# A change to a kernel

A Trainium2 kernel in raw Bass. Each change is traced through the code before it is run; then its result is given, and at the end why.

## The inputs

From the reference program:

~~~python
kernel_name = 'mk_gnn_preln_d2_gnn_r32_a3cde5'
~~~

The reference program's inputs, by name, type and shape:

~~~text
x: float32 [3125, 128]
src: int32 [100000]
dst: int32 [100000]
edge_weight: float32 [100000]
L0_gnn_ln1_g: float32 [128]
L0_gnn_ln1_b: float32 [128]
L0_gnn_W_head: float32 [128, 128]
L0_gnn_W_tail: float32 [128, 128]
L0_gnn_W_ent: float32 [128, 128]
L0_gnn_attn: float32 [1, 8, 16]
L0_gnn_ln2_g: float32 [128]
L0_gnn_ln2_b: float32 [128]
L0_gnn_W_ff1: float32 [512, 128]
L0_gnn_b_ff1: float32 [512]
L0_gnn_W_ff2: float32 [128, 512]
L0_gnn_b_ff2: float32 [128]
L1_gnn_W0: float32 [128, 128]
L1_gnn_b0: float32 [128]
L1_gnn_W1: float32 [128, 128]
L1_gnn_b1: float32 [128]
L1_gnn_W2: float32 [128, 128]
L1_gnn_b2: float32 [128]
~~~

## The kernel

This version passes the check below. Parts that the changes do not touch are left out, as marked.

~~~python
from contextlib import ExitStack
import concourse.bass as bass
from concourse import mybir
F32 = mybir.dt.float32
BF16 = mybir.dt.bfloat16
I32 = mybir.dt.int32
ALU = mybir.AluOpType
ACT = mybir.ActivationFunctionType
AX = mybir.AxisListType
P = 128
N_NODES = 3125
N_EDGES = 100000
F = 128
BN = 125
NB = N_NODES // BN
HEADS, HD = 8, 16
D_FF = 4 * F
FFC = D_FF // P
HOPS, ALPHA, SLOPE, EPS = 5, 0.15, 0.2, 1e-5
LAYERS = 3
TILES = -(-N_EDGES // P)
CHUNKS = 16
ITEM_COUNT = N_EDGES // P + NB
G = 4
SLOTS = 4
PER_ITER = G * SLOTS
ITEMS = -(-ITEM_COUNT // PER_ITER) * PER_ITER
ITERS = ITEMS // PER_ITER
GROUPS = ITERS * SLOTS
# ... lines 30 to 32 left out
KB = -(-ITEMS // P)
BANK = 512
BPB = BANK // F
BANKS = -(-NB // BPB)
BIG = 1e30
EVEN = BN // 16 * 16
EVEN_TILES = TILES // 16 * 16
PAD_ITEMS = ITEMS - ITEM_COUNT
FULL_ITERS = ITERS - PAD_ITEMS
# ... lines 42 to 44 left out
WN = 5
# ... lines 46 to 48 left out
BG = 4
BSLOTS = SLOTS // 2
BUILD_HOPS = HOPS - 1
KW = -(-WIN_ITEM_COUNT // P)
WIN_ITEMS = KW * P
BUILD_ITERS = WIN_ITEMS // (BUILD_HOPS * BSLOTS * BG)
CELL = NB * WN
# ... lines 56 to 66 left out
PROJ = [(q // 2 * BANKS + q % 2 * BPB, min(NB, q // 2 * BANKS + (BPB if q % 2 == 0 else BANKS))) for q in range(7)]
assert PROJ[0][0] == 0 and PROJ[-1][1] == NB and all(p[1] == q[0] for p, q in zip(PROJ, PROJ[1:])) and 2 * BPB - 1 == BANKS
SCANS = 4
EXP_PARTS = 3
RADIX_BITS = 6
RADIX = 1 << RADIX_BITS
# ... lines 73 to 79 stand in the diff
    return k * BPB, min(NB, (k + 1) * BPB)
PARTS = ((0, (BANKS + 1) // 2), ((BANKS + 1) // 2, BANKS))
def part_buckets(part):
    return part[0] * BPB, min(NB, part[1] * BPB)
def gnn_stack(nc, a, out):
    ctx = ExitStack()
    with ctx:
        def sb(name, shape, dt=F32):
            return ctx.enter_context(nc.sbuf_tensor(name, shape, dt))
        def sem(name):
            return ctx.enter_context(nc.semaphore(name))
        def dram(name, shape, dt=F32):
            return nc.dram_tensor(name, shape, dt, kind="Internal").ap()
        tab_he = dram("tab_he", (P * NB, 2 * F))
        edge_fe = dram("edge_fe", (P, ITEMS, F))
        tab_f = dram("tab_f", (P * NB, F))
        FIELDS = ("src", "dst", "edge_weight")
        srt = dram("sorted", (TILES, len(FIELDS), P), I32)
        plain = [dram("sorted_" + n, (TILES, P), I32) for n in FIELDS]
        packed = [dram(f"packed{k}", (TILES * P, 4)) for k in range(SORT_PASSES)]
# ... lines 100 to 105 stand in the diff
        ps = ctx.enter_context(nc.psum_tensor("ps", [P, 8 * BANK], F32))
        def bank(k, n=BANK):
            return ps[:, k * BANK:k * BANK + n]
# ... lines 109 to 114 left out
        ex_it = sb("ex_it", [P, ITEMS, HEADS])
# ... lines 116 to 150 left out
        item_b = sb("item_b", [P, KB], I32)
        ge = sb("ge", [P, KB, NB])
        grp_i = sb("grp_i", [P, 2, GB * G], I32)
        grp_f = sb("grp_f", [P, 2, GB * G])
        grp_hot = sb("grp_hot", [P, GB * G, NB])
        ends = sb("ends", [P, 4])
# ... lines 157 to 162 stand in the diff
        assert L == ITEMS * HEADS
        KEY_MAIN = L - P
# ... lines 165 to 172 left out
        x_sb, na, nb_pad = node
        nb_ = nb_pad[:, 0:NB]
        turned_flat = part(NB * BN)
        hT = turned_flat
        hot_t = turned_flat[0:BN, 0:2 * G * P].rearrange("p (s g e) -> p s g e", s=2, g=G)
# ... lines 178 to 183 stand in the diff
        hot_b = hot_flat[:, 0:SLOTS * G * BN // 2].bitcast(BF16).rearrange("p (s f g) -> p s f g", s=SLOTS, g=G)
        iota_g = hT[:, 0:BN * G // 2].bitcast(BF16).rearrange("p (f g) -> p f g", g=G)
        dloc_b = hT[:, BN * G // 2:BN * G // 2 + KB * P // 2].bitcast(BF16)
        item_deg = ex_it[:].rearrange("p i h -> p (i h)")[:, 0:GB * BN * G].rearrange("p (k n g) -> p k n g", k=GB, g=G)
        dst_all = ga_flat[:, 0:TILES].bitcast(I32)
# ... lines 189 to 192 left out
        row_i = [row_all[:, :, n * P:(n + 1) * P] for n in range(2)]
        row_w = U[:, 0:3 * KB * P].rearrange("p (k n) -> p k n", k=KB)[:, :, 2 * P:3 * P]
        row_f = [ga_flat[:, TILES + k * KB * P:TILES + (k + 1) * KB * P].rearrange("p (k e) -> p k e", e=P) for k in range(3)]
        row_b = nb_.rearrange("p b f -> p (b f)")[:, 0:KB * P].rearrange("p (k e) -> p k e", e=P)
# ... lines 197 to 239 left out
        ex_flat = ex_it[:].rearrange("p i h -> p (i h)")
        ring = [ex_flat[:, 0:wide], ex_flat[:, wide:2 * wide], fe_a[:].rearrange("p b f -> p (b f)")[:, 0:wide],
                x_sb.rearrange("p b f -> p (b f)")[:, 0:wide], ga_flat[:, 0:wide]]
        def cells_of(u):
# ... lines 244 to 249 stand in the diff
        win_rows_in = sem("win_rows_in")
        win_rows_ready = sem("win_rows_ready")
# ... lines 252 to 260 left out
        acc_ready = sem("acc_ready")
        acc_out = [sem(f"acc_out{u}") for u in range(BSLOTS)]
# ... lines 263 to 277 left out
        masks_set = sem("masks_set")
# ... lines 279 to 283 left out
        rows_ready = sem("rows_ready")
# ... lines 285 to 321 left out
        got = [sem(f"got{k}") for k in range(SLOTS)]
        got_first = [sem(f"got_first{k}") for k in range(SLOTS)]
        got_second = [sem(f"got_second{k}") for k in range(SLOTS)]
# ... lines 325 to 329 left out
        sums_out = sem("sums_out")
        gcn_done = sem("gcn_done")
        msgs_ready = sem("msgs_ready")
        groups_done = sem("groups_done")
# ... lines 334 to 361 left out
        x_again = sem("x_again")
        x_used = sem("x_used")
        y_out = sem("y_out")
        def staged_before(s):
            return GROUPS + AHEAD + (s - 1) * GROUPS
        def got_at(s, r, k, r0):
            each = G if s == 0 else G - 2
# ... lines 369 to 380 stand in the diff
            return GROUPS + 1 + 2 * s * GROUPS
        def item_of(r, k, ahead=0):
            return r * PER_ITER + (k + ahead) * G
        def win_item(s, r, u, j=0):
            return r * (BSLOTS * BG) + ((s - 1) * BUILD_ITERS * BSLOTS * BG + u * BG + j)
        def steps_before(s):
            return (s - 1) * BUILD_ITERS * BSLOTS
# ... lines 388 to 402 left out
        def nodes_of(table):
            return table.rearrange("(b p) f -> p b f", p=BN)
# ... lines 405 to 409 left out
        def _(sp):
# ... lines 411 to 435 left out
            sp.sem_inc(edges_sorted, 1)
# ... lines 437 to 441 left out
            sp.wait_ge(rows_ready, 2)
            steps = P // CHUNKS
# ... lines 444 to 453 stand in the diff
                    sp.dma_start(win_d.rearrange("(k p) -> p k", p=P), win_f[:, 0, :],
# ... lines 455 to 459 left out
                with sp.Fori(r0, r1) as r:
                    for k in range(SLOTS):
# ... lines 462 to 467 stand in the diff
            with sp.Fori(0, ITERS) as r:
                for k in range(SLOTS):
                    sp.wait_ge(groups_done, r * SLOTS + (k + 1))
                    sp.dma_start(ga[:, k], edge_fe[:, bass.ds(item_of(r, k), G), :]).then_inc(loaded[k], 16)
            for u in range(BSLOTS):
                sp.sem_inc(acc_out[u], 16 * BG)
            sp.wait_ge(targets_ready, 1)
            for n in range(HOPS):
                if n:
                    with sp.Fori(0, BUILD_ITERS) as r:
                        for u in range(BSLOTS):
# ... lines 479 to 481 left out
                            sp.wait_ge(acc_ready, r * BSLOTS + (steps_before(n) + u + 2))
# ... lines 483 to 485 left out
                if n < HOPS - 1:
                    b0, b1 = part_buckets(PARTS[0])
                    sp.wait_ge(sums_out, n * BANKS + PARTS[0][1])
                    sp.dma_start(rows_of(tab_f)[:, b0:b1], na[:, b0:b1]).then_inc(table_out, 16)
            for u in range(BSLOTS):
                sp.wait_ge(acc_out[u], 16 * BG * (BUILD_HOPS * BUILD_ITERS + 1))
# ... lines 492 to 499 left out
            for u in range(RING):
                if u == 3:
                    sp.wait_ge(dinv_out, 16)
                    sp.dma_start(dinv_row, dinv_d.partition_broadcast(P)).then_inc(dinv_in, 16)
                    sp.wait_ge(x_used, 1)
                if u == 4:
                    sp.wait_ge(ff2_done, BANKS)
# ... lines 507 to 518 left out
            for k in range(BANKS):
                b0, b1 = bank_buckets(k)
                sp.wait_ge(next_out, (LAYERS - 1) * NB + b1)
                sp.dma_start(nodes_of(out)[:, b0:b1], na[0:BN, b0:b1]).then_inc(y_out, 16)
            sp.wait_ge(y_out, 16 * BANKS)
            sp.wait_ge(table_out, 16 * (2 + TABLES * len(PARTS)))
        @block.gpsimd
        def _(pool):
            pool.memset(ident[:], 0.0).then_inc(masks_set, 1)
            pool.wait_ge(masks_set, 1)
            pool.affine_select(out=ident[:], in_=ident[:], compare_op=ALU.not_equal, fill=1.0, base=0,
                               pattern=[[-1, P]], channel_multiplier=1).then_inc(masks_set, 1)
            pool.iota(iota_p[:], pattern=[[1, P]], base=0, channel_multiplier=0,
                      allow_small_or_imprecise_dtypes=True).then_inc(masks_set, 1)
            pool.iota(item_t[:], pattern=[[P, KB]], base=0, channel_multiplier=1).then_inc(masks_set, 1)
            pool.iota(thr[:, 0, :], pattern=[[1, NB + 1]], base=1, channel_multiplier=0,
# ... lines 535 to 540 stand in the diff
                      base=G * (P - 1), channel_multiplier=-G).then_inc(masks_set, 1)
            pool.memset(slide[:], 0.0).then_inc(masks_set, 1)
            pool.wait_ge(masks_set, MASKS)
# ... lines 544 to 548 left out
            with pool.If(pool.value_load(disorder[0:1, 0:1], min_val=0, max_val=TILES * P) != 0):
# ... lines 550 to 553 left out
                pool.affine_select(out=s_lower, in_=s_lower, compare_op=ALU.is_gt, fill=0.0, base=0,
                                   pattern=[[1, P]], channel_multiplier=-1).then_inc(sort_masks, 1)
                for n in range(SORT_PASSES):
                    with pool.Fori(0, TILES) as r:
                        pool.wait_ge(sort_ranked, r + (n * TILES + 1))
                        pool.sem_inc(sort_begun, 1)
# ... lines 560 to 565 left out
            for k in range(KB):
                pool.indirect_dma_start(row_all[:, k, :], None, tiles,
                                        bass.IndirectOffsetOnAxis(ap=item_t[:, k:k + 1], axis=0)).then_inc(rows_in, 16)
            def gather_pass(before, table, to, r0=0, r1=ITERS):
                with pool.Fori(r0, r1) as r:
# ... lines 571 to 577 stand in the diff
                                bass.IndirectOffsetOnAxis(ap=stage[:, k, j:j + 1], axis=0)).then_inc(landed[k], 16)
            pool.wait_ge(table_out, 2 * 16)
            gather_pass(0, tab_he, ga_wide, 0, WIN_GATHER_AT)
            pool.wait_ge(win_known, 1)
            for k in range(KW):
                pool.indirect_dma_start(win_all[:, k, :].bitcast(I32), None, tiles,
                                        bass.IndirectOffsetOnAxis(ap=win_t[:, k:k + 1], axis=0)).then_inc(win_rows_in, 16)
# ... lines 585 to 603 left out
            chain(g.tensor_tensor(of_steps[1], of_steps[0], spares, ALU.subtract))
            chain(g.tensor_tensor(wrow[0:1, :-1], win_same[0:1, 1:], wtmp[:, :-1], ALU.mult))
            chain(g.tensor_copy(wrow[0:1, WIN_ITEMS - 1:], wtmp[:, WIN_ITEMS - 1:]))
            chain(g.tensor_tensor(wtmp, wtmp, wrow[0:1], ALU.subtract))
            chain(g.tensor_tensor(of_steps[1], of_steps[1], spares, ALU.add))
# ... lines 609 to 616 stand in the diff
                c0, c1 = part_buckets(part)
                act.wait_ge(var_ready, n)
                nc.scalar.activation(stat[0:BN, 2, c0:c1], stat[0:BN, 1, c0:c1], ACT.Sqrt).then_inc(std_ready, 1)
            def turn_out(n, part):
                for k in range(*part):
                    b0, b1 = bank_buckets(k)
                    act.wait_ge(turned, n * BANKS + k + 1)
                    nc.scalar.copy(hT[:, b0 * BN:b1 * BN], bank(k, (b1 - b0) * BN)).then_inc(turned_out, 1)
            def stage_group(r, k, ahead=0):
                to = (k + ahead) % SLOTS
                nc.scalar.copy(stage[:, to, :], src_it[:, bass.ds(item_of(r, k, ahead), G)]).then_inc(staged, 1)
            def stage_pass(s):
                with act.Fori(0, ITERS) as r:
# ... lines 630 to 635 stand in the diff
            loads += [(ff1_raw[:], a["L0_gnn_W_ff1"].rearrange("(c p) f -> p c f", p=P)),
                      (ff2_raw[:], a["L0_gnn_W_ff2"]),
# ... lines 638 to 648 left out
            for n, part_ in enumerate(PARTS):
                std(2 + n, part_)
                turn_out(0, part_)
                if n == 0:
# ... lines 653 to 658 stand in the diff
                    nc.scalar.copy(to[0:BN, b0:b1, :], proj_view(q, col)).then_inc(proj_out, 1)
            act.wait_ge(src_ready, 1)
# ... lines 661 to 663 left out
            nc.scalar.copy(item_deg.rearrange("p k n g -> p k (n g)"), ps[:, 0:GB * BANK].rearrange(
# ... lines 665 to 681 left out
            for r0, r1 in cut(WIN_TURN_AT, *range(KEY_LOAD_AT, KEY_LOAD_AT + 5), ITERS):
                if r0 == KEY_LOAD_AT:
                    act.wait_ge(key_out, 16 * (P // CHUNKS))
                    act.wait_ge(win_out, 64)
                if KEY_LOAD_AT <= r0 < KEY_LOAD_AT + 4:
                    for c in range((r0 - KEY_LOAD_AT) * KEY_PER_ITER, (r0 - KEY_LOAD_AT + 1) * KEY_PER_ITER):
                        own = item_key_d[c].rearrange("r e -> (r e)")
                        act.dma_start(key[c * HEADS:(c + 1) * HEADS, :],
                                      own[0:KEY_MAIN].partition_broadcast(HEADS)).then_inc(key_in, 16)
                        act.dma_start(key_last[c * HEADS:(c + 1) * HEADS, :],
                                      own[KEY_MAIN:L].partition_broadcast(HEADS)).then_inc(key_in, 16)
# ... lines 693 to 695 left out
            for n in range(-(-CI // BPB)):
                j0, j1 = n * BPB, min(CI, (n + 1) * BPB)
                act.wait_ge(score_turned, n + 1)
                nc.scalar.copy(e_sc[:, j0 * P:j1 * P], bank(n % BANKS, (j1 - j0) * P)).then_inc(score_out, 1)
# ... lines 700 to 708 left out
            for n in range(EXP_PARTS):
                act.wait_ge(shifted, EXP_PARTS + n + 1)
# ... lines 711 to 718 stand in the diff
            for s in range(1, HOPS):
# ... lines 720 to 729 stand in the diff
            for part_ in PARTS:
                if part_[0]:
                    turn_out(1, part_)
                for q in range(*part_):
                    b0, b1 = bank_buckets(q)
                    n = (b1 - b0) * BN
# ... lines 736 to 752 left out
        def _(pe):
            def clear(banks):
                for k in banks:
                    nc.tensor.matmul(bank(k), zeros[:, 0:P], zeros[:], start=True, stop=False, skip_group_check=True)
# ... lines 757 to 769 stand in the diff
                            mm.then_inc(cell_sums, 1)
                        buckets = buckets_of(pe, item_of(r, k))
                        pe.wait_ge(msgs_ready, r * (2 * SLOTS) + (msgs_before(s) + 2 * (k + 1)))
                        for j, b in enumerate(buckets):
                            if s == 1:
                                nc.tensor.matmul(ps[0:BN, bass.ds(b + W_SUMS, 1)], hot[:, k, j, :],
                                                 w_it[:, bass.ds(r * PER_ITER + (k * G + j), 1)],
                                                 start=False, stop=False, skip_group_check=True)
                            mm = nc.tensor.matmul(ps[0:BN, bass.ds(b * F, F)], hot[:, k, j, :], ga[:, k, j, :],
                                                  start=False, stop=False, skip_group_check=True)
                        mm.then_inc(groups_done, 1)
            def turn(n, rows_, part):
                pe.wait_ge(h_ready, len(PARTS) * n + PARTS.index(part) + 1)
                for k in range(*part):
                    b0, b1 = bank_buckets(k)
# ... lines 785 to 788 left out
            pe.sem_inc(groups_done, SLOTS)
            pe.sem_inc(hots_used, SLOTS)
            pe.wait_ge(masks_set, MASKS)
# ... lines 792 to 827 left out
            for q, (b0, b1) in enumerate(PROJ):
# ... lines 829 to 831 left out
                for b in range(b0, b1):
                    mm = nc.tensor.matmul(bank(q % 2 * BPB + b - b0, 3 * F)[0:BN], hT[:, b * BN:(b + 1) * BN], w_qkv[:],
# ... lines 834 to 849 left out
            for k in range(GB * G):
                mm = nc.tensor.matmul(small[0:BN, 0:NB], item_deg[:, k // G, :, k % G], grp_hot[:, k, :],
# ... lines 852 to 855 left out
            def score_groups(r0, r1):
                with pe.Fori(r0, r1) as r:
                    for k in range(SLOTS):
# ... lines 859 to 865 left out
                        for j, b in enumerate(buckets):
                            mm = nc.tensor.matmul(bank(2 + k % 2)[:, j * F:(j + 1) * F], hot_t[:, k % 2, j, :],
# ... lines 868 to 919 left out
            for part_ in PARTS:
# ... lines 921 to 924 left out
                for q in range(*part_):
                    b0, b1 = bank_buckets(q)
# ... lines 927 to 935 left out
                    for b in range(b0, b1):
                        for c in range(FFC):
                            mm = nc.tensor.matmul(bank(4 + q % 2)[0:BN, (b - b0) * F:(b - b0 + 1) * F],
# ... lines 939 to 943 left out
            for k in range(BANKS):
                pe.wait_ge(turned_out, 2 * BANKS + k + 1)
                b0, b1 = bank_buckets(k)
                for b in range(b0, b1):
                    mm = nc.tensor.matmul(bank(k)[0:BN, (b - b0) * F:(b - b0 + 1) * F],
# ... lines 949 to 958 left out
            for n in range(LAYERS):
                rows_ = (nb_, na)[n % 2]
                if n:
                    pe.wait_ge(next_out, n * NB)
                with pe.Fori(0, NB // RING) as r:
                    for u in range(RING):
                        pe.wait_ge(loops_in, r * RING + (n * NB + u + 1))
                        cells = cells_of(u)
                        for b in range(NB):
                            mm = nc.tensor.matmul(bank(u, BN).rearrange("p (w d) -> p w d", d=WN), rows_[0:BN, b, :],
                                                  cells[:, :, b, :], start=(b == 0), stop=(b == NB - 1))
                        mm.then_inc(conv_done, 1)
# ... lines 971 to 974 left out
        def _(dve):
            count = [0]
            def link(ins):
                count[0] += 1
                ins.then_inc(dve_link, 1)
                dve.wait_ge(dve_link, count[0])
# ... lines 981 to 1000 left out
            def onehots(to, r, k, ahead=0):
                return v.tensor_tensor(to[:, (k + ahead) % SLOTS],
                                       dloc[:, bass.ds(item_of(r, k, ahead), G)].unsqueeze(2).to_broadcast([P, G, BN]),
                                       iota_bn.unsqueeze(1).to_broadcast([P, G, BN]), ALU.is_equal)
            def message_pass(s):
                if s == 0:
# ... lines 1007 to 1014 stand in the diff
                i = win_item(s, r, u)
                v.tensor_tensor(hot_p[:, u], win_p[:, bass.ds(i, BG)].unsqueeze(2).to_broadcast([P, BG, P]),
                                iota_p[:].unsqueeze(1).to_broadcast([P, BG, P]), ALU.is_equal)
                for j in range(BG):
                    i = win_item(s, r, u, j)
                    ins = v.tensor_scalar(prod[:, u, j, :], iota_bn, win_b[:, bass.ds(i, 1)], win_w[:, bass.ds(i, 1)],
                                          ALU.is_equal, ALU.mult)
                ins.then_inc(prod_ready, 1)
            def build_sums(s, r, u):
                dve.wait_ge(cell_sums, r * BSLOTS + (steps_before(s) + u + 1))
                dve.wait_ge(acc_out[u], r * (16 * BG) + 16 * BG * ((s - 1) * BUILD_ITERS + 1))
                for j in range(BG):
                    before = win_acc[:, u, j - 1, 0:CELL] if j else win_acc[:, (u - 1) % BSLOTS, BG - 1, 0:CELL]
                    ins = v.scalar_tensor_tensor(
                        out=win_acc[:, u, j, 0:CELL], in0=before,
                        scalar=win_same[:, bass.ds(win_item(s, r, u, j), 1)],
                        in1=ps[:, 7 * BANK + j * CELL:7 * BANK + (j + 1) * CELL], op0=ALU.mult, op1=ALU.add)
                    if j < BG - 1:
                        ins.then_inc(sum_link, 1)
# ... lines 1034 to 1067 stand in the diff
                    sort_count[0] += 1
                    ins.then_inc(sort_link, 1)
# ... lines 1070 to 1076 left out
                for n in range(SORT_PASSES):
# ... lines 1078 to 1086 left out
                    dve.sem_inc(sort_counted, 1)
                    dve.wait_ge(sort_summed, n + 1)
                    chain(v.tensor_copy(s_base, bank(0, RADIX)))
                    steps, before = [0], sort_count[0]
                    STEPS = 8 + 4 * (n == 0)
                    with dve.Fori(0, TILES) as r:
                        def step(ins):
                            steps[0] += 1
                            ins.then_inc(sort_link, 1)
                            dve.wait_ge(sort_link, r * STEPS + (before + steps[0]))
                        v.tensor_tensor(s_hot, s_iota, s_digit[:, bass.ds(r, 1)].to_broadcast([P, RADIX]),
                                        ALU.is_equal).then_inc(sort_hot, 1)
# ... lines 1099 to 1118 left out
                        dve.sem_inc(sort_ranked, 1)
# ... lines 1120 to 1126 left out
                dve.sem_inc(sort_split, 1)
            dve.sem_inc(scores_done, SLOTS)
            v.memset(zeros[:], 0.0).then_inc(zeros_set, 1)
            v.memset(ones[:], 1.0).then_inc(zeros_set, 1)
            v.memset(nb_pad[:, NB, :], 0.0).then_inc(zeros_set, 1)
# ... lines 1132 to 1137 stand in the diff
            for b in range(NB):
                link(v.tensor_scalar(nb_.rearrange("p b f -> p (b f)")[:, 0:TILES], dst_allf, float(BN * (b + 1)),
                                     0.0, ALU.is_lt, ALU.add, accum_out=thr[:, 1, b:b + 1]))
            dve.sem_inc(counted, 1)
# ... lines 1142 to 1163 left out
            v.tensor_scalar(item_t[:], item_f[:, 2, :], float(TILES - 1), None, ALU.min).then_inc(tiles_known, 1)
# ... lines 1165 to 1184 left out
            for n, part_ in enumerate(PARTS):
# ... lines 1186 to 1188 left out
                v.tensor_tensor(na[0:BN, c0:c1], na[0:BN, c0:c1], over_nodes(B1, c1 - c0), ALU.add).then_inc(h_ready, 1)
                if n == 0:
                    dve.wait_ge(rows_in, KB * 16)
                    v.tensor_tensor(row_f[2], row_i[1], item_f[:, 3, :].unsqueeze(2).to_broadcast([P, KB, P]),
                                    ALU.subtract).then_inc(rows_ready, 1)
                    v.scalar_tensor_tensor(out=row_f[1], in0=row_i[1], scalar=float(KEY), op0=ALU.mult,
                                           in1=item_f[:, 1, :].unsqueeze(2).to_broadcast([P, KB, P]),
                                           op1=ALU.add).then_inc(rows_ready, 1)
                    link(v.tensor_copy(row_f[0], row_i[0]))
                    link(v.tensor_scalar(row_b, row_f[0], -(BN - 1) / 2, 1.0 / BN, ALU.add, ALU.mult))
                    link(v.tensor_scalar(row_b, row_b, ROUND, None, ALU.add))
# ... lines 1200 to 1207 stand in the diff
                dve.wait_ge(proj_out, 2 * (q + 1))
                v.tensor_copy(nb_[0:BN, b0:b1, :], proj_view(q, 1)).then_inc(tails_out, 1)
                v.tensor_scalar(fe_a[0:BN, b0:b1, :], proj_view(q, 2), ALPHA, None,
# ... lines 1211 to 1213 left out
            dve.wait_ge(key_out, 16 * (P // CHUNKS))
            dve.sem_inc(table_ready, 1)
            link(v.tensor_copy(iota_g, iota_bn.unsqueeze(2).to_broadcast([P, BN, G])))
            link(v.tensor_copy(dloc_b, dloc[:]))
            with dve.Fori(0, ITERS) as r:
                for k in range(SLOTS):
                    dve.wait_ge(hots_used, r * SLOTS + (k + 1))
                    v.tensor_tensor(hot_b[:, k], dloc_b[:, bass.ds(item_of(r, k), G)].unsqueeze(1).to_broadcast([P, BN, G]),
                                    iota_g, ALU.is_equal).then_inc(hots_ready, 1)
# ... lines 1223 to 1230 left out
            onehots(hot, 0, 0).then_inc(msgs_ready, 1)
            def reduce_scores(r, k):
                dve.wait_ge(step_link, r * (3 * SLOTS) + (3 * k + 3))
# ... lines 1234 to 1243 stand in the diff
                        v.tensor_tensor(heads, heads, bank(2 + k % 2).rearrange("p (g f) -> p g f", g=G),
                                        ALU.mult).then_inc(step_link, 1)
# ... lines 1246 to 1248 left out
                        v.scalar_tensor_tensor(out=heads, in0=heads, scalar=SLOPE, in1=heads, op0=ALU.mult,
                                               op1=ALU.max).then_inc(step_link, 1)
# ... lines 1251 to 1256 stand in the diff
            dve.wait_ge(table_out, 32)
            by_window = ends_at.rearrange("p (b j) -> p b j", j=WPB)
            run_deg, before_deg = stat[0:BN, 0, :], stat[0:BN, 1, :]
            link(v.tensor_tensor_scan(run_deg, ones[0:BN, 0:NB], deg_n[0:BN], 0.0, ALU.mult, ALU.add))
            tt(before_deg, run_deg, deg_n[0:BN], ALU.subtract)
# ... lines 1262 to 1280 left out
            v.tensor_scalar(win_t[:], win_it[:], float(TILES - 1), None, ALU.min).then_inc(win_known, 1)
# ... lines 1282 to 1290 left out
            v.tensor_tensor(w_dst, w_dst.bitcast(I32),
                            win_f[:, 1, :].unsqueeze(2).to_broadcast([P, KW, P]),
                            ALU.subtract).then_inc(win_rows_ready, 2)
            score_groups(WIN_ROWS_AT, KEY_AT)
            half = KEY_MAIN // 2
            dve.wait_ge(key_in, 16 * 2 * CHUNKS)
# ... lines 1297 to 1314 left out
            def scan_carried(n, to, gaps, data, last, back, summing=False):
# ... lines 1316 to 1322 left out
                row = [rows[0:1, k, :, way] for k in range(4)]
                final, gate, first, last_ = (row[0], row[1], row[3], row[2]) if back else row
                gates, new, run, cut = (carry[0:1, k, :].rearrange("o (h c) -> o h c", h=HEADS) for k in range(4))
# ... lines 1326 to 1348 left out
            for part_ in parts:
                v.tensor_tensor(e_sc[:, part_], e_sc[:, part_], bw[:, part_], ALU.subtract).then_inc(shifted, 1)
# ... lines 1351 to 1355 left out
            dve.sem_inc(sums_known, 1)
            for n, part_ in enumerate(parts):
                dve.wait_ge(sum_logs_ready, n + 1)
                v.tensor_tensor(e_sc[:, part_], e_sc[:, part_], bw[:, part_], ALU.subtract).then_inc(shifted, 1)
            for n in range(-(-CI // BPB)):
                j0, j1 = n * BPB, min(CI, (n + 1) * BPB)
                dve.wait_ge(exp_turned, n + 1)
                v.tensor_copy(ex_it[:, j0 * CHUNKS:j1 * CHUNKS, :].rearrange("p i h -> p (i h)"),
                              bank(n % BANKS, (j1 - j0) * P)).then_inc(exp_out, 1)
            dve.wait_ge(exp_out, -(-CI // BPB))
            dve.sem_inc(acc_ready, 1)
            for n in range(HOPS):
# ... lines 1368 to 1379 left out
                for k in range(BANKS):
                    b0, b1 = bank_buckets(k)
# ... lines 1382 to 1387 stand in the diff
                if n == HOPS - 2:
                    dve.wait_ge(std_ready, 4)
                    link(v.reciprocal(dinv[0:BN], dinv[0:BN]))
                    v.tensor_tensor(dinv[0:BN], dinv[0:BN], w_deg[0:BN], ALU.mult).then_inc(dinv_ready, 1)
            dve.sem_inc(hops_done, 1)
            tt(na[0:BN], na[0:BN], h0[0:BN], ALU.add)
            dve.wait_ge(x_again, 32)
# ... lines 1395 to 1401 left out
            dve.sem_inc(x_used, 1)
            for q in range(BANKS):
                b0, b1 = bank_buckets(q)
# ... lines 1405 to 1408 left out
            dve.wait_ge(ff2_out, BANKS)
            for n, part_ in enumerate(PARTS):
                c0, c1 = part_buckets(part_)
                layernorm(na, h0, nb_, 7 + n, part_)
                v.tensor_scalar(na[0:BN, c0:c1], na[0:BN, c0:c1], 0.0, None, ALU.max).then_inc(h_ready, 1)
            for k in range(BANKS):
                b0, b1 = bank_buckets(k)
# ... lines 1416 to 1468 left out
~~~

## The check

Each version is built for the chip and then run in the instruction-level simulator with its race detector on. The run must end, and the outputs must be finite and agree with the reference within bounds. A version can fail by a data race, a semaphore race, a deadlock, NaN or inf, wrong values, a read of memory that it has not written, or a refusal by the build. The simulator fills memory that was never written with NaN and refuses most reads of bytes that still belong to an earlier tile.

## Change 1, to the kernel above

~~~diff
--- before.py
+++ after.py
@@ -73,7 +73,12 @@
 SORT_PASSES = 2
 assert N_NODES + BN < RADIX ** SORT_PASSES
 W_SUMS = (NB + 1) * F
-MASKS = 9
+MASKS = 10
+ON_PE = 2
+PE_CHUNK = CHUNKS - ON_PE
+SPLIT = 3
+KEY_BASE = 0x3000
+REP = 4
 assert PER_ITER == CHUNKS and ITEMS % CHUNKS == 0 and CHUNKS * HEADS == P and NB * BN == N_NODES
 assert W_SUMS + NB + 1 <= BANKS * BANK and BANKS < 8
 def bank_buckets(k):
@@ -100,6 +105,8 @@
         item_bucket_d = dram("item_bucket_d", (KB * P,), I32)
         item_key_d = dram("item_key_d", (CHUNKS, KB * P // CHUNKS, P))
         adj = dram("adj", (P, WINDOWS + WIN_SPARE, ROW))
+        item_src_d = dram("item_src_d", (KB * P // CHUNKS, ON_PE, P), BF16)
+        picks_d = dram("picks_d", (ITERS, ON_PE, P, NB * P), BF16)
         win_d = dram("win_d", (WIN_ITEMS,))
         cols_d = dram("cols_d", (P, 3 * WIN_ITEMS))
         dinv_d = dram("dinv_d", (N_NODES,))
@@ -157,6 +164,12 @@
         rows = sb("rows", [1, 4, HEADS, CHUNKS])
         carry = sb("carry", [1, 5, HEADS * CHUNKS])
         carry_col = sb("carry_col", [P, 4])
+        picks = sb("picks", [P, ON_PE, NB, P], BF16)
+        src_row = sb("src_row", [P, ON_PE, P], BF16)
+        node_key = sb("node_key", [P, NB, REP], BF16)
+        node_key_i = picks[:, 1].rearrange("p b e -> p (b e)")[:, 0:2 * NB * REP].bitcast(I32)
+        src_key = picks[:, 0].rearrange("p b e -> p (b e)")[:, 0:KB * P].rearrange("p (k e) -> p k e", e=P)
+        split_high = sb("split_high", [P, NB - 16, SPLIT, F], BF16)
         U = sb("U", [P, 3 * L])
         gap = sb("gap", [P, L + 2], BF16)
         e_sc, fw, bw = (U[:, k * L:(k + 1) * L] for k in range(3))
@@ -178,6 +191,9 @@
         ga_flat = part(SLOTS * G * 2 * F)
         ga_wide = ga_flat.rearrange("p (s g f) -> p s g f", s=SLOTS, g=G)
         ga = ga_flat.rearrange("p (s n) -> p s n", s=SLOTS)[:, :, 0:G * F].rearrange("p s (g f) -> p s g f", g=G)
+        rest = ga_flat.rearrange("p (s n) -> p s n", s=SLOTS)[:, :, G * F:2 * G * F]
+        split_low = x_sb.rearrange("p b f -> p (b f)")[:, 0:16 * SPLIT * F // 2].bitcast(BF16).rearrange(
+            "p (b n f) -> p b n f", n=SPLIT, f=F)
         ffa = ga_flat[:, 0:FFC * BPB * BN].rearrange("p (c n) -> p c n", c=FFC)
         hot_flat = part(SLOTS * G * BN)
         hot = hot_flat.rearrange("p (s g f) -> p s g f", s=SLOTS, g=G)
@@ -244,6 +260,23 @@
             return ring[u][0:BN].rearrange("p (w n) -> p w n", n=ROW)[:, :, 0:CELL].rearrange(
                 "p w (b d) -> p w b d", b=NB)
         turned_q = hot_flat[:, 0:RING * BN].rearrange("p (u n) -> p u n", n=BN)
+        def split_of(b0, b1):
+            return split_low[:, b0:b1] if b1 <= 16 else split_high[:, b0 - 16:b1 - 16]
+        def rest_of(k):
+            b0, b1 = bank_buckets(k)
+            return rest[0:BN, k % SLOTS, 0:(b1 - b0) * F].rearrange("p (b f) -> p b f", f=F)
+        src_keys = sem("src_keys")
+        srcs_out = sem("srcs_out")
+        src_row_in = [sem(f"src_row_in{t}") for t in range(ON_PE)]
+        picks_made = [sem(f"picks_made{t}") for t in range(ON_PE)]
+        picks_out = [sem(f"picks_out{t}") for t in range(ON_PE)]
+        picks_in = [sem(f"picks_in{t}") for t in range(ON_PE)]
+        high_ready = sem("high_ready")
+        rest_ready = sem("rest_ready")
+        mid_ready = sem("mid_ready")
+        split_ready = sem("split_ready")
+        rows_gathered = sem("rows_gathered")
+        rows_used = sem("rows_used")
         win_counted = sem("win_counted")
         win_summed = sem("win_summed")
         win_known = sem("win_known")
@@ -369,12 +402,14 @@
             before = 0 if s == 0 else G * ITERS + (G - 2) * ITERS * (s - 1)
             if k < SLOTS - 1:
                 return r * (16 * each) + 16 * (before + each)
-            skipped = PAD_ITEMS * s
+            assert s == 0
             if r0 < FULL_ITERS:
-                return r * (16 * each) + 16 * (before + each - skipped)
-            return r * (16 * (each - 1)) + 16 * (before - skipped + FULL_ITERS + each - 1)
+                return r * (16 * each) + 16 * each
+            return r * (16 * (each - 1)) + 16 * (FULL_ITERS + each - 1)
         def led_at(s, r):
             return r * 16 + 16 * (ITERS * (s - 1) + 1)
+        def picked_before(s):
+            return (s - 1) * ITERS
         def cut(*at):
             return list(zip(at[:-1], at[1:]))
         def msgs_before(s):
@@ -444,10 +479,22 @@
             for n in range(steps):
                 sp.dma_start(item_key_d.rearrange("c (k n) e -> n c k e", n=steps)[n],
                              row_f[1][n * CHUNKS:(n + 1) * CHUNKS]).then_inc(key_out, 16)
+            sp.wait_ge(src_keys, 1)
+            for n in range(steps):
+                sp.dma_start(item_src_d.rearrange("(k n) c e -> n c k e", n=steps)[n],
+                             src_key[n * CHUNKS + PE_CHUNK:(n + 1) * CHUNKS]).then_inc(srcs_out, 16)
             sp.sem_inc(stored[SLOTS - 1], 16)
+            for t in range(ON_PE):
+                sp.sem_inc(picks_out[t], 16)
             sp.wait_ge(table_ready, 1)
             sp.dma_start(rows_of(tab_he[:, 0:F]), na).then_inc(table_out, 16)
             sp.dma_start(rows_of(tab_he[:, F:2 * F]), x_sb).then_inc(table_out, 16)
+            def load_src_row(r, t):
+                sp.dma_start(src_row[:, t, :], item_src_d[bass.ds(r, 1), t, :].rearrange(
+                    "o e -> (o e)").partition_broadcast(P)).then_inc(src_row_in[t], 16)
+            sp.wait_ge(srcs_out, 16 * steps)
+            for t in range(ON_PE):
+                load_src_row(0, t)
             for r0, r1 in cut(0, WIN_OUT_AT, FULL_ITERS, ITERS):
                 if r0 == WIN_OUT_AT:
                     sp.wait_ge(win_known, 1)
@@ -462,6 +509,12 @@
                         sp.wait_ge(got[k], got_at(0, r, k, r0))
                         sp.dma_start(edge_fe[:, bass.ds(item_of(r, k), G), :],
                                      ga_wide[:, k, :, F:2 * F]).then_inc(stored[k], 16)
+                        if k % 2:
+                            t = k // 2
+                            sp.wait_ge(picks_made[t], r + 1)
+                            sp.dma_start(picks_d[bass.ds(r, 1), t].rearrange("o p n -> (o p) n"),
+                                         picks[:, t].rearrange("p b e -> p (b e)")).then_inc(picks_out[t], 16)
+                            load_src_row(r + 1, t)
             sp.wait_ge(shares_ready, EXP_PARTS)
             for k in range(SLOTS):
                 sp.wait_ge(stored[k], 16 * (ITERS + (k == SLOTS - 1)))
@@ -535,6 +588,7 @@
                       allow_small_or_imprecise_dtypes=True).then_inc(masks_set, 1)
             pool.iota(step5[:], pattern=[[WN, WPB]], base=WN - 1, channel_multiplier=-1,
                       allow_small_or_imprecise_dtypes=True).then_inc(masks_set, 1)
+            pool.iota(node_key_i, pattern=[[BN, NB], [0, REP]], base=KEY_BASE, channel_multiplier=1).then_inc(masks_set, 1)
             pool.iota(win_it[:], pattern=[[P, KW]], base=0, channel_multiplier=1,
                       allow_small_or_imprecise_dtypes=True).then_inc(masks_set, 1)
             pool.iota(grp_i[:, 0, :].rearrange("p (k g) -> p k g", g=G), pattern=[[G * P, GB], [1, G]],
@@ -571,7 +625,11 @@
                     for k in range(SLOTS):
                         pool.wait_ge(staged, r * SLOTS + (before + k + 1))
                         pool.sem_inc(begun, 1)
-                        for j in range(G - (k == SLOTS - 1 and r0 >= FULL_ITERS)):
+                        if table is tab_he:
+                            here = G - (k == SLOTS - 1 and r0 >= FULL_ITERS)
+                        else:
+                            here = G - (k == SLOTS - 1) * ON_PE
+                        for j in range(here):
                             landed = got if table is tab_he else (got_first, got_second, got, got)[j]
                             pool.indirect_dma_start(
                                 to[:, k, j, :], None, table,
@@ -609,8 +667,7 @@
             g.tensor_copy(target[:], wtmp).then_inc(targets_ready, 1)
             for s in range(1, HOPS):
                 pool.wait_ge(table_out, 16 * (2 + s * len(PARTS)))
-                for r0, r1 in cut(0, FULL_ITERS, ITERS):
-                    gather_pass(staged_before(s), tab_f, ga, r0, r1)
+                gather_pass(staged_before(s), tab_f, ga)
         @block.scalar
         def _(act):
             def std(n, part=(0, BANKS)):
@@ -630,6 +687,20 @@
                     for k in range(SLOTS):
                         act.wait_ge(groups_done, r * SLOTS + (s * GROUPS + k + 1))
                         stage_group(r, k)
+                        if k % 2 == 0:
+                            t = k // 2
+                            act.dma_start(picks[:, t].rearrange("p b e -> p (b e)"),
+                                          picks_d[bass.ds(r, 1), t].rearrange("o p n -> (o p) n")
+                                          ).then_inc(picks_in[t], 16)
+            def split_table(n):
+                for k in range(BANKS):
+                    b0, b1 = bank_buckets(k)
+                    act.wait_ge(sums_out, n * BANKS + k + 1)
+                    nc.scalar.copy(split_of(b0, b1)[0:BN, :, 0, :], na[0:BN, b0:b1]).then_inc(high_ready, 1)
+                for k in range(BANKS):
+                    b0, b1 = bank_buckets(k)
+                    act.wait_ge(rest_ready, n * BANKS + k + 1)
+                    nc.scalar.copy(split_of(b0, b1)[0:BN, :, 1, :], rest_of(k)).then_inc(mid_ready, 1)
             for p0, p1 in ((0, EVEN), (EVEN, BN)):
                 act.dma_start(h0[p0:p1], nodes_of(a["x"])[p0:p1]).then_inc(x_in, 16)
             loads = [(w_raw[:, k, :], a[n]) for k, n in enumerate(("L0_gnn_W_head", "L0_gnn_W_tail", "L0_gnn_W_ent"))]
@@ -653,6 +724,7 @@
                     for v, to in enumerate((dloc, w_it)):
                         act.wait_ge(rows_turned, v + 1)
                         nc.scalar.copy(to[:], turned_rows(v)).then_inc(items_ready, 1)
+            act.wait_ge(srcs_out, 16 * (P // CHUNKS))
             for q, (b0, b1) in enumerate(PROJ):
                 act.wait_ge(proj_done, q + 1)
                 for col, to in ((0, na), (2, x_sb)):
@@ -711,8 +783,6 @@
                 nc.scalar.activation(e_sc[:, n * w:(n + 1) * w], e_sc[:, n * w:(n + 1) * w],
                                      ACT.Exp).then_inc(shares_ready, 1)
             act.wait_ge(exp_out, -(-CI // BPB))
-            for p0, p1 in ((0, EVEN), (EVEN, BN)):
-                act.dma_start(x_sb[p0:p1], nodes_of(a["x"])[p0:p1]).then_inc(x_again, 16)
             act.wait_ge(win_out, 64)
             act.dma_start(wrow, win_d.partition_broadcast(P)).then_inc(wrow_in, 16)
             act.dma_start(U[:, cols_at:cols_at + 3 * WIN_ITEMS], cols_d).then_inc(cols_in, 16)
@@ -720,10 +790,16 @@
                 b0, b1 = part_buckets(PARTS[1])
                 act.wait_ge(sums_out, s * BANKS)
                 act.dma_start(rows_of(tab_f)[:, b0:b1], na[:, b0:b1]).then_inc(table_out, 16)
+                split_table(s - 1)
+                for t in range(ON_PE):
+                    act.wait_ge(picks_out[t], 16 * (ITERS + 1))
                 stage_pass(s)
                 if s == 1:
                     act.wait_ge(var_ready, 4)
                     nc.scalar.activation(dinv[0:BN], dinv[0:BN], ACT.Sqrt).then_inc(std_ready, 1)
+            act.wait_ge(groups_done, SLOTS + HOPS * GROUPS)
+            for p0, p1 in ((0, EVEN), (EVEN, BN)):
+                act.dma_start(x_sb[p0:p1], nodes_of(a["x"])[p0:p1]).then_inc(x_again, 16)
             std(5, PARTS[0])
             turn_out(1, PARTS[0])
             std(6, PARTS[1])
@@ -757,13 +833,30 @@
             def sum_pass(s):
                 for r0, r1 in ((0, BUILD_ITERS), (BUILD_ITERS, ITERS)) if s else ((0, ITERS),):
                     sum_groups(s, r0, r1, s > 0 and r0 == 0)
+            def gather_rows(s, r, t, building):
+                if building:
+                    pe.wait_ge(acc_ready, r * BSLOTS + (steps_before(s) + t + 1))
+                else:
+                    pe.wait_ge(rows_used, r * ON_PE + (picked_before(s) * ON_PE + t))
+                pe.wait_ge(picks_in[t], r * 16 + 16 * (picked_before(s) + 1))
+                for b in range(NB):
+                    mm = nc.tensor.matmul(bank(7, SPLIT * F), picks[0:BN, t, b, :],
+                                          split_of(b, b + 1)[0:BN].rearrange("p b n f -> p (b n f)"),
+                                          start=(b == 0), stop=(b == NB - 1))
+                mm.then_inc(rows_gathered, 1)
             def sum_groups(s, r0, r1, building):
+                if s and r0 == 0:
+                    pe.wait_ge(split_ready, s * BANKS)
+                if s and not building:
+                    pe.wait_ge(acc_ready, steps_before(s + 1) + 1)
                 with pe.Fori(r0, r1) as r:
                     for k in range(SLOTS):
-                        if building and k % 2 == 0:
+                        if s and k % 2 == 0:
+                            gather_rows(s, r, k // 2, building)
+                        if building and k % 2:
                             u = k // 2
                             pe.wait_ge(prod_ready, r * BSLOTS + (steps_before(s) + u + 1))
-                            pe.wait_ge(acc_ready, r * BSLOTS + (steps_before(s) + u + 1))
+                            pe.wait_ge(rows_used, r * ON_PE + (picked_before(s) * ON_PE + u + 1))
                             for j in range(BG):
                                 mm = nc.tensor.matmul(ps[:, 7 * BANK + j * CELL:7 * BANK + (j + 1) * CELL],
                                                       hot_p[:, u, j, :], prod[:, u, j, :], start=True, stop=True)
@@ -1007,8 +1100,7 @@
                     first_hop()
                 else:
                     onehots(hot, 0, 0).then_inc(msgs_ready, 1)
-                    build_factors(s, 0, 0)
-                    for r0, r1 in cut(0, FULL_ITERS, BUILD_ITERS - 1, BUILD_ITERS, ITERS - 1, ITERS):
+                    for r0, r1 in cut(0, BUILD_ITERS, ITERS - 1, ITERS):
                         message_groups(s, r0, r1)
                 dve.wait_ge(groups_done, SLOTS + (s + 1) * GROUPS)
             def build_factors(s, r, u):
@@ -1034,34 +1126,69 @@
                         dve.wait_ge(sum_link, r * (BSLOTS * (BG - 1)) + ((steps_before(s) + u) * (BG - 1) + j + 1))
                 ins.then_inc(acc_ready, 1)
                 dve.wait_ge(acc_ready, r * BSLOTS + (steps_before(s) + u + 2))
-            def weigh(r, k):
-                rows_ = ga[:, k].rearrange("p g (h d) -> p (g h) d", h=HEADS)
-                by = ex_it[:, bass.ds(item_of(r, k), G), :].rearrange("p g h -> p (g h)").unsqueeze(2).to_broadcast(
-                    [P, G * HEADS, HD])
-                v.tensor_tensor(rows_, rows_, by, ALU.mult).then_inc(msgs_ready, 1)
+            def weigh(r, k, n=G):
+                rows_ = ga[:, k, 0:n].rearrange("p g (h d) -> p (g h) d", h=HEADS)
+                by = ex_it[:, bass.ds(item_of(r, k), n), :].rearrange("p g h -> p (g h)").unsqueeze(2).to_broadcast(
+                    [P, n * HEADS, HD])
+                return v.tensor_tensor(rows_, rows_, by, ALU.mult)
+            def weigh_gathered(s, r, t):
+                dve.wait_ge(rows_gathered, r * ON_PE + (picked_before(s) * ON_PE + t + 1))
+                by = ex_it[:, bass.ds(r * PER_ITER + (PE_CHUNK + t), 1), :].rearrange("p g h -> p (g h)").unsqueeze(
+                    2).to_broadcast([P, HEADS, HD])
+                row = ga[:, SLOTS - 1, G - ON_PE + t]
+                v.tensor_reduce(row, bank(7, SPLIT * F).rearrange("p (n f) -> p f n", n=SPLIT), AX.X,
+                                ALU.add).then_inc(rows_used, 1)
+                dve.wait_ge(rows_used, r * ON_PE + (picked_before(s) * ON_PE + t + 1))
+                row = row.rearrange("p (h d) -> p h d", h=HEADS)
+                v.tensor_tensor(row, row, by, ALU.mult)
             def first_hop():
                 with dve.Fori(0, ITERS) as r:
                     for k in range(SLOTS):
                         dve.wait_ge(loaded[k], r * 16 + 16)
                         onehots(hot, r, k).then_inc(msgs_ready, 1)
-                        weigh(r, k)
+                        weigh(r, k).then_inc(msgs_ready, 1)
             def message_groups(s, r0, r1):
                 with dve.Fori(r0, r1) as r:
                     for k in range(SLOTS):
                         dve.wait_ge(got_first[k], led_at(s, r))
                         dve.wait_ge(got_second[k], led_at(s, r))
-                        dve.wait_ge(got[k], got_at(s, r, k, r0))
-                        weigh(r, k)
-                        if k < SLOTS - 1 or r1 < ITERS:
-                            r_, k_ = (r, k + 1) if k < SLOTS - 1 else (r + 1, 0)
+                        if k < SLOTS - 1:
+                            dve.wait_ge(got[k], got_at(s, r, k, r0))
+                            weigh(r, k).then_inc(msgs_ready, 1)
+                        else:
+                            weigh(r, k, G - ON_PE).then_inc(msgs_ready, 1)
+                        more = k < SLOTS - 1 or r1 < ITERS
+                        r_, k_ = (r, k + 1) if k < SLOTS - 1 else (r + 1, 0)
+                        if more:
                             dve.wait_ge(groups_done, r * SLOTS + (s * GROUPS + k + 2))
                             dve.wait_ge(got_first[k_], led_at(s, r_))
                             onehots(hot, r, k, 1).then_inc(msgs_ready, 1)
-                        if r0 < BUILD_ITERS and k % 2 == 0:
+                        if k % 2 == 0:
+                            weigh_gathered(s, r, k // 2)
+                        if r0 < BUILD_ITERS and k % 2:
                             build_sums(s, r, k // 2)
-                        elif r0 < BUILD_ITERS and (k < SLOTS - 1 or r1 < BUILD_ITERS):
-                            dve.wait_ge(got_second[k_], led_at(s, r_))
-                            build_factors(s, r_, k_ // 2)
+                        elif r0 < BUILD_ITERS:
+                            if k == 0:
+                                dve.wait_ge(got_second[k_], led_at(s, r_))
+                            build_factors(s, r, k // 2)
+            def split_table(n):
+                def rests(k):
+                    b0, b1 = bank_buckets(k)
+                    dve.wait_ge(high_ready, n * BANKS + k + 1)
+                    if k >= SLOTS:
+                        dve.wait_ge(split_ready, n * BANKS + k - SLOTS + 1)
+                    v.tensor_tensor(rest_of(k), na[0:BN, b0:b1], split_of(b0, b1)[0:BN, :, 0, :],
+                                    ALU.subtract).then_inc(rest_ready, 1)
+                def lows(k):
+                    b0, b1 = bank_buckets(k)
+                    dve.wait_ge(mid_ready, n * BANKS + k + 1)
+                    v.tensor_tensor(split_of(b0, b1)[0:BN, :, 2, :], rest_of(k), split_of(b0, b1)[0:BN, :, 1, :],
+                                    ALU.subtract).then_inc(split_ready, 1)
+                for k in range(BANKS + 2):
+                    if k < BANKS:
+                        rests(k)
+                    if k >= 2:
+                        lows(k - 2)
             def sort_edges():
                 sort_count = [0]
                 def chain(ins):
@@ -1132,6 +1259,7 @@
             dve.wait_ge(masks_set, MASKS)
             dve.wait_ge(dst_in, 32)
             link(v.tensor_scalar(step5[:], step5[:], 0.0, None, ALU.is_ge))
+            link(v.tensor_copy(node_key[:].rearrange("p b q -> p (b q)"), node_key_i.bitcast(BF16)[:, 0:2 * NB * REP:2]))
             link(v.tensor_copy(dst_allf, dst_all))
             link(v.scalar_tensor_tensor(out=nb_.rearrange("p b f -> p (b f)")[:, 0:TILES], in0=dst_allf, scalar=0.0,
                                         in1=dst_next, op0=ALU.add, op1=ALU.is_gt, accum_out=thr[:, 1, NB:NB + 1]))
@@ -1200,8 +1328,12 @@
                     link(v.tensor_scalar(row_b, row_b, -ROUND, None, ALU.add))
                     link(v.scalar_tensor_tensor(out=row_f[0], in0=row_b, scalar=-float(BN), in1=row_f[0], op0=ALU.mult,
                                                 op1=ALU.add))
-                    v.scalar_tensor_tensor(out=row_f[0], in0=row_f[0], scalar=float(NB), in1=row_b, op0=ALU.mult,
-                                           op1=ALU.add).then_inc(rows_ready, 1)
+                    link(v.scalar_tensor_tensor(out=row_f[0], in0=row_f[0], scalar=float(NB), in1=row_b, op0=ALU.mult,
+                                                op1=ALU.add))
+                    dve.sem_inc(rows_ready, 1)
+                    link(v.tensor_scalar(row_b.bitcast(I32), row_i[0], float(KEY_BASE), None, ALU.add))
+                    link(v.tensor_copy(src_key, row_b.bitcast(BF16)[:, :, 0:2 * P:2]))
+                    dve.sem_inc(src_keys, 1)
             dve.wait_ge(rows_turned, 3)
             v.tensor_copy(src_it[:], turned_rows(2)).then_inc(src_ready, 1)
             for q, (b0, b1) in enumerate(PROJ):
@@ -1234,10 +1366,19 @@
                 v.tensor_reduce(ex_it[:, bass.ds(item_of(r, k), G), :],
                                 ga_wide[:, k % SLOTS, :, 0:F].rearrange("p g (h d) -> p g h d", h=HEADS),
                                 AX.X, ALU.add).then_inc(scores_done, 1)
+            def make_picks(r, t):
+                dve.wait_ge(src_row_in[t], r * 16 + 16)
+                dve.wait_ge(picks_out[t], r * 16 + 16)
+                by = [P, NB, P // REP, REP]
+                v.tensor_tensor(picks[:, t].rearrange("p b (m q) -> p b m q", q=REP),
+                                src_row[:, t].rearrange("p (m q) -> p m q", q=REP).unsqueeze(1).to_broadcast(by),
+                                node_key[:].unsqueeze(2).to_broadcast(by), ALU.is_equal).then_inc(picks_made[t], 1)
             def score_groups(r0, r1):
                 with dve.Fori(r0, r1) as r:
                     for k in range(SLOTS):
                         onehots(hot, r, k, 1).then_inc(msgs_ready, 1)
+                        if k % 2 == 0:
+                            make_picks(r, k // 2)
                         heads = ga_wide[:, k, :, 0:F]
                         dve.wait_ge(got[k], got_at(0, r, k, r0))
                         dve.wait_ge(tails_ready, r * SLOTS + (k + 1))
@@ -1251,6 +1392,7 @@
                         dve.wait_ge(step_link, r * (3 * SLOTS) + (3 * k + 2))
                         v.tensor_tensor(heads, heads, attn_ps.unsqueeze(1).to_broadcast([P, G, F]),
                                         ALU.mult).then_inc(step_link, 1)
+            dve.wait_ge(srcs_out, 16 * (P // CHUNKS))
             score_groups(0, 1)
             score_groups(1, WIN_COUNT_AT)
             ends_at, ends_i, junk = win_tmp
@@ -1382,6 +1524,8 @@
                     v.tensor_tensor(na[0:BN, b0:b1], bank(k, (b1 - b0) * F)[0:BN].rearrange("p (b f) -> p b f", f=F),
                                     fe_a[0:BN, b0:b1], ALU.add).then_inc(sums_out, 1)
                 dve.wait_ge(sums_out, (n + 1) * BANKS)
+                if n < HOPS - 1:
+                    split_table(n)
                 if n == 1:
                     link(v.tensor_scalar(w_deg[0:BN], stat[0:BN, 0, :], 0.0, None, ALU.is_gt))
                     v.tensor_scalar(dinv[0:BN], stat[0:BN, 0, :], 1e-30, None, ALU.max).then_inc(var_ready, 1)
~~~

### Trace

1. The diff in order.
 - Constants: MASKS 9 to 10, ON_PE=2, PE_CHUNK=14, SPLIT=3, KEY_BASE=0x3000, REP=4.
 - DRAM: item_src_d, picks_d.
 - SBUF: picks, src_row, node_key, split_high; views node_key_i, src_key, rest, split_low (on x_sb).
 - Sixteen semaphores; got_at loses its skipped term; picked_before is added.
 - SP: src_key stores, src_row loads, picks stores in the first gather loop.
 - Pool: one iota; later hops gather 2 rows in slot 3 instead of 4, or 3 from `FULL_ITERS` on.
 - ACT: picks loads, split_table, a wait on srcs_out, x_again moved after the hops.
 - PE: gather_rows into bank 7; build products move to odd k.
 - DVE: weigh_gathered, split_table, make_picks, key conversions.

2. Sizes. ITEM_COUNT = 781+25 = 806, ITEMS = 816, ITERS = 51, KB = 7, FULL_ITERS = 41, BANKS = 7. item_src_d has 7*128/16 = 56 rows. Does `load_src_row(r + 1, t)` overrun at r=50? It reads row 51, below 56, and the eight stores cover rows k*8+n for all k<7. In bounds and written. picks is 12800 B, src_row 512, node_key 200, split_high 9*3*128*2 = 6912: 20424 B in all. The other allocations are partly left out, so the total cannot be formed.

3. Keys. Pool's iota writes 100 int32 through node_key_i: BASE + 125b + p, four copies. Its pattern has two dims and the output view one; 25*4 = 100 matches the count. DVE waits masks_set for 10, and the only counted addition is this iota, so the old total of 9 plus one agrees. The largest key is 12288+3124 = 15412 = 0x3C34, a positive normal bf16; the low halves are taken with step 2. Distinct ids give distinct values, so `is_equal` is exact. src_key adds the same base to row_i[0] as int32; values stay below 2^24. Each step is linked before the next.

4. Item mapping. Partition n*16+14+t of src_key at k is item k*128+n*16+14+t, stored at row k*8+n, column t. Iteration r therefore picks items r*16+14 and 15, which are slot 3, j=2 and 3: exactly the rows Pool stops gathering. Node order b*BN+p matches na through nodes_of.

5. picks during scoring. src_key lies in picks[:,0]; could make_picks overwrite it while SP reads? `dve.wait_ge(srcs_out, 16 * (P // CHUNKS))` needs all 128, so no. r=0 needs picks_out 16, supplied by sem_inc; r=1 needs 32, the first store; r=50 needs 816. Total 16*52, which ACT awaits as 16*(ITERS+1). src_row is reloaded only after picks_made reaches r+1. SP's store at (r,1) needs DVE's (r,0), and DVE's (r+1,0) needs SP's (r,1): no cycle there. SP's WIN_OUT_AT wait on win_known is left out as to its iteration number; DVE already ran within reach of SP through slot reuse.

6. split_table. ACT's seven highs need only sums_out. DVE's rests(4) waits for split_ready 1, from lows(0), issued at loop index 2, which needs mid_ready 1, which needs rest_ready 1. ACT reaches the mids after the highs. No cycle. rest_of(4) reuses slot 0 after lows(0), which followed the mid copy. split_low needs 3072 of x_sb's 3200 floats; the boundary at bucket 16 falls on a bank boundary. Three bf16 parts recover the fp32 row closely.
 Is x_sb free? The old code reloaded it after exp_out, so it had no other use during hops; the reload now waits `groups_done, SLOTS + HOPS * GROUPS`, after PE's last read of split_low. DVE's x_again wait still comes later. Apart from DVE's own reads, the second half of ga was last read by the stored DMAs, and SP waits for `stored` before the loads that DVE awaits.

7. Bank 7. gather_rows writes 384 floats, start on b=0 and none after. The Trainium skill's PSUM page says start clears the bank's bits in the written quadrants; build products share that bank, so the two must not be open together. Trip r=0, s=1: gather t=0 waits acc_ready 1; DVE reduces and raises rows_used 1; PE's k=1 build waits rows_used 1; DVE's build_sums raises acc_ready 2; gather t=1 waits acc_ready 2; k=3 build waits rows_used 2. Strict alternation. After building, gather waits acc_ready for the whole hop, then rows_used r*2+t. r=50, t=1, s=4 waits 101+306 = 407; the prior reduces are 153*2+50*2+1 = 407. It agrees. W_SUMS ends at 3354, below bank 7's 3584.

8. DVE and PE deadlock. At k=0 DVE weighs, makes the next one-hots, reduces the gathered rows, then makes factors for u=0. PE at k=1 needs that prod_ready and rows_used before cell sums; DVE waits cell_sums at its k=1. PE issues the products before its msgs_ready wait. The same at k=2,3. The removed initial build_factors is replaced by the one at k=0, 2.

9. ga slot 3. weigh_gathered at k=0 writes ga[:,3,2] while group (r-1,3) might still be read? The groups_done wait there covers only (r-1,1). rows_gathered, however, comes from a PE matmul issued after group (r-1,3), and the tensor engine page has matmuls completing in program order. That closes it. The final multiply has no increment; weigh at k=3 on the FIFO Vector engine signals afterwards. The reduce-to-multiply read is guarded by the rows_used wait.

10. picks in hops. ACT's load for (r,t) follows groups_done for group (r-1,2t), whose matmuls follow gather (r-1,t). PE waits picks_in 16*(51*(s-1)+r+1). DRAM reads follow full picks_out counts.

11. Pool counts. got_first and got_second still rise once per iteration in every slot; got[3] is no longer awaited in later hops. For k<3, got_at adds 32 per iteration, two landings. Pad items now carry the rows of valid nodes, finite, instead of stale ones. weigh_gathered multiplies them by the same ex_it.

12. Weighing. No printed line leaves a wait unmet or a pair unordered. The riskiest new access is DVE's write into ga slot 3 at k=0, closed by `rows_gathered`. Residual risks are SBUF space and the one-dim iota output. The forecast is a pass.

Verdict before the run: it passes the check (chance of passing: 77 in 100).

### Result

The version deadlocked.

~~~text
DeadlockException: Deadlock detected!
simulate(): machine quiescent with 12 timeline(s) still parked — deadlock:
  Core 0: DVE waits for ACT, ACT waits for DVE.
  The program has branches, so an instruction said to be still to come may never run.
  Core 0: DVE is stuck at I-9802 (TensorTensor, kernel.py:1180): high_ready (Sem110) is 7 and must be >= 8. ACT I-2197 (TensorCopy, kernel.py:699) would add 1, but comes 2 instructions after I-2193, where ACT is stuck; 20 more instructions would add to it.
  Core 0: ACT is stuck at I-2193 (Activation, kernel.py:799): var_ready (Sem224) is 3 and must be >= 4. DVE I-9834 (TensorScalarPtr, kernel.py:1531) would add 1, but comes 18 instructions after I-9802, where DVE is stuck; 4 more instructions would add to it.
  Core 0: PL is stuck at I-1418 (RegisterMove, just after kernel.py:634): table_out (Sem233) is 80 and must 
~~~

## Trying a fix

DVE stops in `rests(0)` of `split_table(1)`: `high_ready` has the seven copies of table 0 and needs an eighth, which ACT's `split_table(1)` makes at `s == 2`. ACT is still at the end of `s == 1`, where the `Sqrt` of `dinv` waits for `var_ready` 4 and has 3. DVE raises the fourth in its `if n == 1:` block, which the change left behind the new `split_table(n)` call. Each engine thus waits for an instruction that the other has queued behind its own wait. Pool only follows: `table_out` 80 is 16 times 5, and hop 2 needs 96, whose last 16 come from ACT's store at `s == 2`; the message is cut before its number. Step 6 of the trace checked `split_table` alone and missed this. This repair issues the degree block first. Moving the DVE call below it restores the old order, and neither ACT's order nor any count changes.

~~~diff
--- before.py
+++ after.py
@@ -1525,9 +1525,9 @@
                                     fe_a[0:BN, b0:b1], ALU.add).then_inc(sums_out, 1)
                 dve.wait_ge(sums_out, (n + 1) * BANKS)
-                if n < HOPS - 1:
-                    split_table(n)
                 if n == 1:
                     link(v.tensor_scalar(w_deg[0:BN], stat[0:BN, 0, :], 0.0, None, ALU.is_gt))
                     v.tensor_scalar(dinv[0:BN], stat[0:BN, 0, :], 1e-30, None, ALU.max).then_inc(var_ready, 1)
+                if n < HOPS - 1:
+                    split_table(n)
                 if n == HOPS - 2:
                     dve.wait_ge(std_ready, 4)
~~~

`var_ready` 4 now needs no table copy of ACT, so the `Sqrt` runs and ACT reaches `split_table(1)`, whose copies release DVE. The later wait for `std_ready` 4 at `n == HOPS - 2` follows that `Sqrt` and closes no cycle. The moved block reads `stat` and writes `w_deg` and `dinv`, which the split does not touch; counts and space stay as they were. Hops 2 to 4 and the final reload of `x_sb` have not run yet, so a hidden fault remains possible. Chance of passing: 84 in 100.

The patched version passed the check.

The check passes, so the run confirms the cycle and its cure; the patched version was not run on a chip. The patch cures the fault and adds no wait: in the pass for `n == 1` the degree block is issued ahead of the split, and in the other passes the order is as before. It gives up no part of the change, only the split's chance to start ahead of that block. No printed line shows another place to mend. The try's "`var_ready` 4 now needs no table copy of ACT" is too wide: DVE reaches it only after hop 1, which uses ACT's copies of table 0. Those stand ahead of the `Sqrt`; what is no longer needed is the copies of table 1. The lines that place `stat`, `w_deg` and `dinv` are left out, so the try's statement that the split does not touch them rests on the run and not on printed code.

## Why change 1 failed

Two in-order streams deadlock when each waits for a signal that the other issues only after its own wait. The rule comes from the code and the message. Before the change, DVE had no printed wait on ACT between the sums and the degree block, so the `Sqrt` was always fed. A chip would hang too: the Trainium skill's page on debugging hangs names unsatisfiable semaphore waits as a cause.

The trace in hindsight. Step 6 went wrong. It said "ACT's seven highs need only sums_out" and "No cycle", testing only the waits inside the two `split_table` functions. The diff's context printed the obstacle right after `stage_pass(s)`, under `if s == 1:`, and on DVE the matching increment directly below the inserted call, under `if n == 1:`. Setting the two streams side by side for `n == 1`, `s == 1` and `s == 2` would have shown the cycle; no step visited either line.

Step 12's "No printed line leaves a wait unmet" falls with it. Step 11's "finite, instead of stale ones" about pad rows was stated without all of the lines that set the pad items' sources. Step 5 left the `WIN_OUT_AT` wait partly on a guess, "within reach of SP through slot reuse". The recounts in steps 2, 5 and 7 hold: 56 rows, 16*52 for `picks_out`, and 407 for `rows_used`.

To carry over. When a call that waits on another engine is inserted into an engine's stream, in a loop or not, list what the caller still has to signal below the call, and check the other engine for a wait on any of those signals, direct or through a third engine, ahead of its matching part, including under conditions that hold for one iteration only.
